# A change to a kernel

A Trainium2 kernel in raw Bass. Each change is traced through the code before it is run; then its result is given, and at the end why.

## The inputs

From the reference program:

~~~python
kernel_name = 'mk_adaln_ffn_d1_seqx_r2_4e4282'
~~~

The reference program's inputs, by name, type and shape:

~~~text
x: float32 [8, 512, 512]
cond_256: float32 [8, 128]
L0_cond_q_right: float32 [4, 128]
L0_cond_spectral_gate: float32 [1, 1, 1, 128]
L0_ffn_gate_w: float32 [8, 512]
L0_ffn_w1: float32 [8, 512, 512]
L0_ffn_w2: float32 [8, 512, 512]
~~~

## The kernel

This version passes the check below. Parts that the changes do not touch are left out, as marked.

~~~python
import numpy as np
from contextlib import ExitStack
import concourse.bass as bass
from concourse import mybir
FP32 = mybir.dt.float32
F32R = mybir.dt.float32r
FP16 = mybir.dt.float16
U32 = mybir.dt.uint32
I32 = mybir.dt.int32
ALU = mybir.AluOpType
ACT = mybir.ActivationFunctionType
AX = mybir.AxisListType
P = 128
B, T_SEQ, D = 8, 512, 512
N = B * T_SEQ
NT = N // P
E, F = 8, 512
CAP = N // E
C4 = D // P
F4 = F // P
S4 = CAP // P
LAST = E - 1
TG = 512
NG = N // TG
TPG = TG // P
# ... lines 26 to 33 stand in the diff
ZW = 3 * E
UNASSIGNED = 16.0
SPARE = CAP
NEPS = 1e-8
THRESHOLD = 0.9
KEY_ULP = 2.0 ** -23
ABOVE = 2.0 ** -24 * (1 + 2.0 ** -20)
G8, G9 = 2.0 ** -8, 2.0 ** -9
WIDTH, WIDTH1 = 0.25, 0.125
BINS = ([(0.0, 0.0 - G9)] + [(31 * k * G8, 31 * k * G8 - G9) for k in range(1, 8)]
        + [(1.25, 1.5 - G9), (447 * G8, 447 * G8 - G9), (2.25, 682 * G8), (745 * G8, 745 * G8 - G9), (3.375, 3.75 - G9),
# ... lines 45 to 51 stand in the diff
NL = TL * E
def table(*columns):
    spans, at = {}, 0
    for name, width in columns:
        spans[name] = (at, at + width)
# ... lines 57 to 66 stand in the diff
NQ = QS + 32
SA = [[1, -1, -1, -1], [1, 1, -1, 1], [1, 1, 1, -1], [1, -1, 1, 1]]
SB = [[1, 1, 1, 1], [-1, 1, -1, 1], [-1, 1, 1, -1], [-1, -1, 1, 1]]
def build(nc, xt_d, x_d, small_d, w1_d, w2_d, cf_d, cg_d, ca_d, ch_d, out_d):
    probs_d = nc.dram_tensor("probs_scratch", (N * ZW, 1), FP32, kind="Internal").ap()
    ctx = ExitStack()
    with ctx:
        ctx.enter_context(nc.allow_low_precision(reason="counts up to 256 are exact in float16"))
        def sb(name, shape, dt=FP32):
            return ctx.enter_context(nc.sbuf_tensor(name, shape, dt))
        def sem(name):
            return ctx.enter_context(nc.semaphore(name))
        cf = sb("cf", [P, NCF])
        cg = sb("cg", [P, NCG])
        ca = sb("ca", [P, NCA], FP16)
        ch = sb("ch", [P, NCH], FP16)
        small = sb("small", [P, NQ])
        cfv = lambda k: cf[:, CF[k][0]:CF[k][1]]
        cgv = lambda k: cg[:, CG[k][0]:CG[k][1]]
        cav = lambda k: ca[:, CA[k][0]:CA[k][1]]
        chv = lambda k: ch[:, CH[k][0]:CH[k][1]]
# ... lines 88 to 95 left out
        region = sb("region", [P, XRING * C4 * TG])
        xt = region[:, :].rearrange("p (r c n) -> p r c n", r=XRING, c=C4 // 2)
        probs = sb("probs", [P, NT, ZW])
        key = sb("key", [P, NT, E])
        cent = sb("cent", [P, 2, TPG * 2, E])
        key16 = sb("key16", [P, TPG * 2, E], FP16)
        rmax = sb("rmax", [P, 2, TPG * 2])
# ... lines 103 to 120 stand in the diff
        incl = sb("incl", [P, E, 2, NT], FP16)
        rows = sb("rows", [P, E, 2, NR], FP16)
        begin = sb("begin", [P, E, 2])
        after = [sb(f"after{i}", [P, 2, CAP], FP16) for i in range(2)]
        before_slot = sb("before_slot", [P, S4, NT], FP16)
# ... lines 126 to 141 left out
        hf = sb("hf", [P, 2, CAP])
# ... lines 143 to 145 left out
        ysb = sb("ysb", [P, S4, D])
        warm = sb("warm", [P, 1])
        ahead = xg[0][:, 0, :].bitcast(FP16)[:, 0:2 * TPG * 2 * E * (E - 1)].rearrange("p (b t e k) -> p b t e k", b=2, e=E, k=E - 1)
        mass = xg[0][:, 1, 0:TPG * 2 * E * (E - 1)].rearrange("p (t e k) -> p t e k", e=E, k=E - 1)
# ... lines 150 to 155 stand in the diff
        vbank = bank[6][:, 0:S4 * NR].rearrange("p (s r) -> p s r", r=NR)
        x0bank = lambda s, js: bank[5 if js.start else (0, 1, 4, 5)[s]][:, :].rearrange("p (c n) -> p c n", c=C4)
        pbank, lbank, rbank, nbank = bank[1:3], [bank[0], bank[3]], bank[4:6], bank[7]
        fbank, kbank, cbank, obank, dbank = [bank[i] for i in (0, 3, 4, 5)], bank[6], bank[1:3], bank[3], bank[7]
        HALF = CAP // 2
# ... lines 161 to 168 stand in the diff
        w2_in = sem("w2_in")
        out_base, probs_out = sem("out_base"), sem("probs_out")
        squares, roots = sem("squares"), sem("roots")
        rot_ready, diag_ready, fold_mm = sem("rot_ready"), sem("diag_ready"), sem("fold_mm")
        gate_folded, parts_mm, parts_ev, logits_mm = sem("gate_folded"), sem("parts_mm"), sem("parts_ev"), sem("logits_mm")
        dve_step, blank_ready = sem("dve_step"), sem("blank_ready")
# ... lines 175 to 181 stand in the diff
            sem(n) for n in ("incl_ready", "off_mm", "rows_mm", "rows_ready", "begin_ready"))
        after_ready, v_mm, gath_ready, slots_ready = (sem(n) for n in ("after_ready", "v_mm", "gath_ready", "slots_ready"))
        xg_in = [[sem(f"xg_in{b}{i}") for i in range(S4)] for b in range(2)]
        score_in = [sem(f"score_in{i}") for i in range(2)]
        xt_mm, x_hi, x_lo = sem("xt_mm"), sem("x_hi"), sem("x_lo")
        w1_term, w1_rot, w1_hi, w1_lo = sem("w1_term"), sem("w1_rot"), sem("w1_hi"), sem("w1_lo")
        w2_hi, w2_lo = sem("w2_hi"), sem("w2_lo")
        h_mm, h_act, h_hi, h_lo = sem("h_mm"), sem("h_act"), sem("h_hi"), sem("h_lo")
        y_mm, y_ev = sem("y_mm"), sem("y_ev")
        added = [sem(f"added{i}") for i in range(S4)]
# ... lines 192 to 237 left out
        def _(pool):
# ... lines 239 to 248 left out
            def gather_scores(e):
                pool.wait_ge(slots_ready, e + 1)
# ... lines 251 to 255 left out
            def scatter(e, s):
# ... lines 257 to 260 left out
                pool.indirect_dma_start(out_d, bass.IndirectOffsetOnAxis(scat[:, e, s:s + 1], 0), ysb[:, s, :], None,
                                        compute_op=ALU.add if e < LAST else ALU.bypass).then_inc(added[s], 16)
            def gather_sums():
                pool.wait_ge(xt_mm, X0 + C4 * (LAST - 1))
                for k in range(S4):
                    pool.wait_ge(added[k], 16 * LAST)
# ... lines 267 to 272 stand in the diff
            gather_scores(0)
            for e in range(E):
# ... lines 275 to 285 left out
        def _(act):
# ... lines 287 to 293 left out
            def w1_high(e, j):
                act.wait_ge(w1_rot, C4 * e + j + 1)
                if e >= 2:
                    act.wait_ge(h_mm, F4 * (e - 1))
                nc.scalar.activation(w1h[e % 2][:, j, :], w1rot[:, j, :], ACT.Copy).then_inc(w1_hi, 1)
            def w2_high(e):
                act.wait_ge(w2_in, 16 * (e + 1))
                if e >= 2:
                    act.wait_ge(y_mm, S4 * (e - 1))
                nc.scalar.activation(w2h[e % 2][:, :, :], w2raw[:, :, :], ACT.Copy).then_inc(w2_hi, 1)
# ... lines 304 to 330 left out
            def diagonal(j):
# ... lines 332 to 334 left out
                for i in range(C4):
                    last = nc.scalar.activation(diag[:, j * C4 + i, :], cfv("ident"), ACT.Copy, scale=rot[:, j, i:i + 1])
                last.then_inc(diag_ready, 1)
            def part_out(c):
# ... lines 339 to 341 left out
                nc.scalar.activation(parts[:, c % 2, :], pbank[c % 2][:, 0:2 * P], ACT.Copy).then_inc(parts_ev, 1)
# ... lines 343 to 345 left out
            def w1_folded(j):
                act.wait_ge(fold_mm, j + 1)
# ... lines 348 to 399 stand in the diff
                    w1_high(1, 1)
# ... lines 401 to 412 stand in the diff
                    continue
                if more:
                    w1_high(e + 1, 1)
                    w1_first(e + 1, 2)
                hidden(e, 3)
                if more:
                    x_high(e + 1, 0)
# ... lines 420 to 429 stand in the diff
                    if e + 2 < E:
                        w1_first(e + 2, 0)
                    y_out(e, 3)
        @block.vector
        def _(dve):
            steps = [0]
            def then(ins):
                steps[0] += 1
                ins.then_inc(dve_step, 1)
                dve.wait_ge(dve_step, steps[0])
            def rotate_w1(e, j):
                dst = w1rot[:, j, :]
                dve.wait_ge(w1_term, C4 * (e - 1) + j + 1)
                for i in range(1, C4):
                    ins = nc.vector.scalar_tensor_tensor(dst, w1raw[:, e % 2, i, :], rot[:, j, i:i + 1], dst,
# ... lines 445 to 452 left out
            def w2_low(e):
                dve.wait_ge(w2_hi, e + 1)
                nc.vector.tensor_tensor(w2l[e % 2][:, :, :], w2raw[:, :, :], w2h[e % 2][:, :, :].bitcast(FP32),
                                        ALU.subtract).then_inc(w2_lo, 1)
            def x_low(e, j):
                dve.wait_ge(x_hi, X0 + C4 * (e - 1) + j + 1)
                nc.vector.tensor_tensor(xl[:, j, :], xbank[j][:, :], xh[:, j, :].bitcast(FP32),
                                        ALU.subtract).then_inc(x_lo, 1)
            def x_low0(s):
                for done, js in zip(X0_DONE[s], X0_PARTS[s]):
                    dve.wait_ge(x_hi, done)
                    last = nc.vector.tensor_tensor(xl[:, js, s * P:(s + 1) * P], x0bank(s, js)[:, js],
                                                   xh[:, js, s * P:(s + 1) * P].bitcast(FP32), ALU.subtract)
                last.then_inc(x_lo, 1)
            def h_low(e, f):
                n = F4 * e + f
                dve.wait_ge(h_hi, n + 1)
                nc.vector.tensor_tensor(tiled(hl, e, f), paired(hf[:, n % 2, :], e), tiled(hh, e, f).bitcast(FP32),
                                        ALU.subtract).then_inc(h_lo, 1)
            def slots_after(e):
                if e < 2:
# ... lines 474 to 480 stand in the diff
                    for m in range(2):
                        last = nc.vector.tensor_scalar(after[e % 2][:, m, cs], chv("iota")[:, cs], first[:, m:m + 1], None, ALU.is_ge)
                    last.then_inc(after_ready, 1)
            def rows_of_slots(e, s0, s1):
                then(nc.vector.tensor_tensor(before_slot[:, s0:s1, :], vbank[:, s0:s1, 0:NT],
                                             cgv("slot")[:, s0:s1].unsqueeze(2).to_broadcast([P, s1 - s0, NT]), ALU.is_le))
                then(nc.vector.tensor_reduce(tabg[:, s0:s1], before_slot[:, s0:s1, :], AX.X, ALU.add))
                nc.vector.tensor_tensor(gath[:, e, s0:s1], tabg[:, s0:s1], vbank[:, s0:s1, NT], ALU.add).then_inc(gath_ready, 1)
            def slot_tables(e):
                dve.wait_ge(v_mm, e + 2)
                rows_of_slots(e, *((S4 // 2, S4) if e == 0 else (0, S4)))
                then(nc.vector.tensor_tensor(tabf[:, :], tabg[:, :], vbank[:, :, NT], ALU.add))
                then(nc.vector.tensor_scalar(tabg[:, :], tabf[:, :], float(N - 1), None, ALU.min))
                nc.vector.tensor_scalar(pidx[:, e, :], tabg[:, :], float(ZW), float(e), ALU.mult, ALU.add)
                then(nc.vector.scalar_tensor_tensor(tabx[:, :], tabf[:, :], float(N), cgv("slot"), ALU.is_ge, ALU.mult))
                nc.vector.tensor_tensor(scat[:, e, :], tabf[:, :], tabx[:, :], ALU.add).then_inc(slots_ready, 1)
            def count_tokens(e0, e1, edges=tb):
                w = e1 - e0
                flat = lambda x: x[:, e0:e1].rearrange("p e m t -> p (e m t)")
                for m, op in enumerate((ALU.is_lt, ALU.is_equal)):
                    ins = nc.vector.tensor_tensor(mask[:, e0:e1, m, :], key[:, :, e0:e1].rearrange("p t e -> p e t"),
                                                  edges[:, e0:e1].unsqueeze(2).to_broadcast([P, w, NT]), op)
                then(ins)
                nc.vector.tensor_tensor_scan(flat(incl), seg[:, 0:w * 2 * NT], flat(mask), 0.0, ALU.mult,
                                             ALU.add).then_inc(incl_ready, 1)
# ... lines 506 to 541 left out
            def assign(c):
# ... lines 543 to 557 left out
                nc.vector.tensor_scalar(left[:, :, :], csum[:, :, :], THRESHOLD, UNASSIGNED, ALU.is_ge,
                                        ALU.mult).then_inc(prob_ready, 1)
                dve.wait_ge(prob_ready, c + 1)
            def order_keys(c):
                b, w, sl = c % 2, TPG * 2, slice(*CHUNKS[c])
# ... lines 563 to 568 left out
                if c >= 2:
                    dve.wait_ge(lev_mm, c - 1)
            def key_levels(c, h):
                ts = slice(h * TPG, (h + 1) * TPG)
                nc.vector.tensor_tensor(lev[c % 2][:, ts].rearrange("p t (l e) -> p t l e", e=E),
                                        cav("levels").rearrange("p (l e) -> p l e", e=E).unsqueeze(1).to_broadcast([P, TPG, TL, E]),
# ... lines 575 to 580 stand in the diff
            for c in range(len(CHUNKS)):
                assign(c)
                order_keys(c)
                key_levels(c, 0)
                if c + 1 < len(CHUNKS):
                    centre(c + 1)
# ... lines 587 to 682 stand in the diff
                if more:
                    rotate_w1(e + 1, 3)
                    x_low(e + 1, 2)
# ... lines 686 to 691 stand in the diff
                if s == 0:
                    dve.wait_ge(score_in[LAST % 2], 16 * S4 * (LAST // 2 + 1))
                dve.wait_ge(added[s], 16 * LAST)
                dve.wait_ge(xg_in[E % 2][s], 16 * (E // 2 + 1))
                nc.vector.scalar_tensor_tensor(ysb[:, s, :], ybank[n % 2][:, :], score[:, LAST % 2, s:s + 1], xg[E % 2][:, s, :],
                                               ALU.mult, ALU.add).then_inc(y_ev, 1)
# ... lines 698 to 700 left out
        def _(pe):
            ident = cfv("ident")
# ... lines 703 to 709 stand in the diff
                    if e == 0 and s % 2 == 0:
                        pe.wait_ge(after_ready, 1 + s // 2)
                    if e == 0 and s == 2:
                        last.then_inc(v_mm, 1)
                        keep_clock(2, cbank[1])
                        pe.wait_ge(gath_ready, 1)
                    for m in range(2):
                        last = nc.tensor.matmul(vbank[:, s, :], after[e % 2][:, m, s * P:(s + 1) * P], rows[:, e, m, :],
                                                start=(m == 0), stop=(m == 1))
                last.then_inc(v_mm, 1)
            def transpose_x(e, chunks):
                for s in range(S4):
                    pe.wait_ge(xg_in[e % 2][s], 16 * (e // 2 + 1))
                for j in chunks:
                    if j == 0:
# ... lines 725 to 730 stand in the diff
                        last = nc.tensor.transpose(xbank[j][:, s * P:(s + 1) * P], xg[e % 2][:, s, j * P:(j + 1) * P], ident)
                    last.then_inc(xt_mm, 1)
            def transpose_x0(s):
                pe.wait_ge(xg_in[0][s], 16)
                for js in X0_PARTS[s]:
                    for j in range(C4)[js]:
                        last = nc.tensor.transpose(x0bank(s, js)[:, j, :], xg[0][:, s, j * P:(j + 1) * P], ident)
                    last.then_inc(xt_mm, 1)
            def keep_clock(n, spare, blank=None):
                at, row = (cav("ones"), chv("iota")) if blank is None else (blank[:, 0:P], blank)
                for _ in range(n):
                    nc.tensor.matmul(spare[:, :], at, row, start=True, stop=True)
# ... lines 743 to 746 left out
            def layer1(e, f):
                if f == 0:
                    pe.wait_ge(w1_lo, C4 * (e + 1))
# ... lines 750 to 759 left out
                for j in range(C4):
                    if f == 0:
                        pe.wait_ge(x_lo, C4 * e + j + 1)
                    last = nc.tensor.matmul(dst, w1h[e % 2][:, j, fs], xl[:, j, :], start=False, stop=(j == C4 - 1))
# ... lines 764 to 771 stand in the diff
                if n >= 2:
                    pe.wait_ge(h_act, n - 1)
                ns = slice(HALF * (n // 2), HALF * (n // 2 + 1))
                for i in range(2):
                    f = 2 * (n % 2) + i
# ... lines 777 to 782 stand in the diff
                        nc.tensor.matmul(dst, w1l[0][:, j, fs], xh[:, j, ns], start=False, stop=False)
                    if n % 2 == 0 and i == 0:
                        pe.wait_ge(x_lo, S4 // 2 * (1 + n // 2))
                    for j in range(C4):
                        last = nc.tensor.matmul(dst, w1h[0][:, j, fs], xl[:, j, ns], start=False, stop=(j == C4 - 1))
                last.then_inc(h_mm, 1)
# ... lines 789 to 823 left out
            def count_ahead(c):
                pe.wait_ge(ahead_ready, c + 1)
                for k in range(E - 1):
                    last = nc.tensor.matmul(rbank[c % 2][:, 0:TPG * 2 * E], cav("same"), ahead[:, c % 2, :, :, k],
                                            start=(k == 0), stop=(k == E - 2))
                last.then_inc(rank_mm, 1)
# ... lines 830 to 841 left out
            def folds(q0, q1):
                for q in range(q0, q1):
                    fold(q // C4, q % C4)
# ... lines 845 to 848 left out
            for c in range(len(CHUNKS)):
# ... lines 850 to 857 left out
                if c in (1, 3):
                    count_ahead(c - 1)
# ... lines 860 to 862 left out
                if c == 2:
# ... lines 864 to 894 stand in the diff
                starts_out = starts_of(n, e0, e1)
# ... lines 896 to 915 stand in the diff
            keep_clock(1, cbank[1])
            for e in range(E):
                if e == 0:
# ... lines 919 to 936 stand in the diff
                if e == 0:
                    layer2(e, 1)
                if e + 1 < E:
# ... lines 940 to 945 stand in the diff
    cg = np.zeros((P, NCG), np.float32)
    ca = np.zeros((P, NCA), np.float16)
# ... lines 948 to 965 stand in the diff
    ca[:, slice(*CA["levels"])] = np.repeat([at for at, _ in BINS[1:]], E)[None]
    ch[:, slice(*CH["iota"])] = np.arange(CAP)[None]
    above = p[:, None] == p[None] - 1
    corner = (p[:, None] == P - 1) & (p[None] == 0)
    ch[:, slice(*CH["diff"])] = np.eye(P) - above
    ch[:, slice(*CH["shift"])] = above
    ch[:, slice(*CH["nwrap"])] = -1.0 * corner
# ... lines 973 to 979 stand in the diff
    import concourse.bacc as bacc
    from concourse.bass_utils import run_bass_kernel_spmd
    rows = np.concatenate([np.asarray(x).reshape(N, D), np.zeros((P, D), np.float32)])
    xt = np.ascontiguousarray(rows[0:N].reshape(P, NG // 2, 2, TPG, 2, C4 // 2, P).transpose(1, 4, 6, 5, 3, 2, 0))
# ... lines 984 to 987 left out
    signs = np.broadcast_to(np.concatenate([np.ravel(SA), np.ravel(np.transpose(SB))]).astype(np.float32), (P, 32))
    small = np.ascontiguousarray(np.concatenate(
        [cond, right, np.asarray(L0_cond_spectral_gate).reshape(P, 1), cond[:, xor.ravel()], right[:, xor.ravel()], gw, signs],
        axis=1))
    w1 = np.ascontiguousarray(np.asarray(L0_ffn_w1).reshape(E, F, C4, P).transpose(0, 3, 2, 1))
    w2 = np.ascontiguousarray(np.asarray(L0_ffn_w2).reshape(E, D, F4, P).transpose(0, 3, 2, 1))
    cf, cg, ca, ch = shape_constants()
# ... lines 995 to 1003 left out
~~~

## The check

Each version is built for the chip and then run in the instruction-level simulator with its race detector on. The run must end, and the outputs must be finite and agree with the reference within bounds. A version can fail by a data race, a semaphore race, a deadlock, NaN or inf, wrong values, a read of memory that it has not written, or a refusal by the build. The simulator fills memory that was never written with NaN and refuses most reads of bytes that still belong to an earlier tile.

## Change 1, to the kernel above

~~~diff
--- before.py
+++ after.py
@@ -26,8 +26,10 @@
 CHUNKS = ((0, 8), (8, 16), (16, 24), (24, 32))
 GW = 32
 XRING = 4
-KV, KA = 4, 3
-KT = KV + KA
+SETS, SE = 2, E // 2
+KP = 2
+KC = 4
+KT = KP * KC
 ROUNDS = 7
 TC = P // E
 NR = NT + 1
@@ -45,7 +47,7 @@
            (4.375, 1228 * G8), (5.375, 1493 * G8), (6.375, 1755 * G8), (7.375, 2015 * G8), (8.5, 8.5 - WIDTH)])
 TL = len(BINS) - 1
 SPLIT = 1.25
-EARLY = 13 * N // 16
+EARLY = 11 * N // 16
 X0_PARTS = ((slice(0, C4),), (slice(0, 2), slice(2, C4)), (slice(0, C4),), (slice(0, C4),))
 X0_DONE = ((1,), (2, 3), (4,), (5,))
 X0 = X0_DONE[-1][-1]
@@ -57,10 +59,10 @@
         at += width
     return spans, at
 CF, NCF = table(("ident", P))
-CG, NCG = table(("sel", E), ("slot", S4), ("start", KT), ("need", KT), ("step", ROUNDS * KT), ("offset", ROUNDS * KT),
-                ("tops", NL))
+CG, NCG = table(("sel", E), ("slot", S4), ("first", SETS * KC), ("second", SETS * KC), ("need", SETS * KT),
+                ("step", ROUNDS * SETS * KC), ("delta", ROUNDS * SETS * KC), ("tops", TL * SE))
 CA, NCA = table(("same", P), ("ones", P), ("levels", NL))
-CH, NCH = table(("iota", CAP), ("chunks", P), ("lower", P), ("diff", P), ("shift", P), ("nwrap", P), ("wrap", P),
+CH, NCH = table(("iota", CAP), ("chunks", KP * P), ("lower", P), ("diff", P), ("shift", P), ("nwrap", P), ("wrap", P),
                 ("rowbase", 2))
 QA, QB, QG = 13, 29, 45
 QS = QG + E * C4
@@ -103,18 +105,18 @@
         rsum = sb("rsum", [P, 2, TPG * 2])
         csum = sb("csum", [P, TPG * 2, E])
         left = sb("left", [P, TPG * 2, E])
-        below = sb("below", [P, NL])
-        top = sb("top", [P, 1])
-        keys = sb("keys", [P, N // TC])
-        hits = region[:, 0:KT * N // TC // 2].bitcast(FP16).rearrange("p (k n) -> p k n", k=KT)
-        base = sb("base", [P, 2, KT])
-        thr = sb("thr", [P, 2, KT])
-        nxt = sb("nxt", [P, KT])
-        cnt = sb("cnt", [P, 2, KT], FP16)
+        below = sb("below", [P, TL, SE])
+        level_counts = sb("level_counts", [P, NL])
+        top = sb("top", [P, SETS])
+        keys = sb("keys", [P, SETS, N // TC])
+        hits = region[:, S4 * D:S4 * D + KC * N // TC // 2].bitcast(FP16).rearrange("p (k n) -> p k n", k=KC)
+        thr = sb("thr", [P, 2, KC])
+        nxt = sb("nxt", [P, KC])
+        cnt = sb("cnt", [P, 2, KC], FP16)
         passed = sb("passed", [P, KT])
         best = sb("best", [P, 1])
         edge = sb("edge", [P, 2])
-        scale = sb("scale", [P, 3])
+        scale = sb("scale", [P, SETS, 3])
         tb = sb("tb", [P, E])
         mask = sb("mask", [P, E, 2, NT], FP16)
         seg = sb("seg", [P, E * 2 * NT], FP16)
@@ -150,6 +152,7 @@
         lev = [sb("lev", [P, TPG * 2, NL], FP16)[:, :, :],
                xg[0][:, 2:4, :].rearrange("p s d -> p (s d)").bitcast(FP16)[:, 0:TPG * 2 * NL].rearrange("p (t l) -> p t l", l=NL)]
         parts = hf[:, :, 0:2 * P]
+        spread = [hf[:, q, 2 * P:4 * P].rearrange("p (t k e) -> p t k e", k=KP, e=SE) for q in range(SETS)]
         diag = ysb[:, :, :].rearrange("p s d -> p (s d)").rearrange("p (q c) -> p q c", c=P)
         bank = [ctx.enter_context(nc.psum_tensor(f"bank{i}", [P, 512], FP32)) for i in range(8)]
         xbank, hbank, ybank = [bank[i] for i in (0, 1, 7, 0)], bank[2:4], bank[4:6]
@@ -161,8 +164,16 @@
         halved = lambda a, n: a[:, 2 * (n % 2):2 * (n % 2) + 2, HALF * (n // 2):HALF * (n // 2 + 1)]
         tiled = lambda a, e, n: halved(a, n) if e == 0 else a[:, n, :]
         paired = lambda a, e: a.rearrange("p (f n) -> p f n", f=2) if e == 0 else a
-        starts_of = lambda n, e0, e1: (obank[:, 0:2 * (e1 - e0)] if n == 0 else
-                                       dbank[:, 512 - 2 * (e1 - e0):512]).rearrange("p (e m) -> p e m", m=2)
+        starts_of = lambda n, e0, e1: (obank[:, 0:2 * (e1 - e0)], dbank[:, 504:504 + 2 * (e1 - e0)],
+                                       kbank[:, 192:192 + 2 * (e1 - e0)])[n].rearrange("p (e m) -> p e m", m=2)
+        steps_of = lambda n, w: (dbank, dbank, kbank[:, 256:512])[n][:, 0:2 * w * NT].rearrange("p (e m t) -> p e m t", m=2, t=NT)
+        edges_of = lambda q: kbank[:, 160:160 + SE]
+        set_keys = [kbank[:, 0:N // TC], kbank[:, N // TC:2 * N // TC]]
+        set_counts = lambda q, r: (cbank[r % 2][:, 0:KT] if q == 0 else
+                                   (dbank[:, 400 + KT * (r % 2):400 + KT * (r % 2 + 1)] if r in (0, 1, 4, 5) else
+                                    kbank[:, 176:176 + KT]))
+        first_thr = lambda q, r: cgv("first")[:, KC * q:KC * (q + 1)] if r == 0 else thr[:, r % 2, :]
+        done = lambda q, r: ROUNDS * q + r + 1
         small_in, cf_in, cg_in, ca_in, ch_in = (sem(n) for n in ("small_in", "cf_in", "cg_in", "ca_in", "ch_in"))
         xt_in = [sem(f"xt_in{i}") for i in range(XRING)]
         w1_in = [sem(f"w1_in{i}") for i in range(2)]
@@ -175,7 +186,7 @@
         centred, exped, prob_ready = sem("centred"), sem("exped"), sem("prob_ready")
         ahead_ready, rank_mm = sem("ahead_ready"), sem("rank_mm")
         lev_ready, lev_mm = sem("lev_ready"), sem("lev_mm")
-        key_ready, key_mm = sem("key_ready"), sem("key_mm")
+        spread_ready, key_ready, key_mm, keys_out = [sem(f"spread_ready{q}") for q in range(SETS)], sem("key_ready"), sem("key_mm"), sem("keys_out")
         thr_ready, cnt_v, cnt_a, cnt_mm = sem("thr_ready"), sem("cnt_v"), sem("cnt_a"), sem("cnt_mm")
         base_ready, tb_mm = sem("base_ready"), sem("tb_mm")
         incl_ready, off_mm, rows_mm, rows_ready, begin_ready = (
@@ -267,6 +278,14 @@
                 for s in range(S4):
                     pool.indirect_dma_start(xg[E % 2][:, s, :], None, out_d,
                                             bass.IndirectOffsetOnAxis(scat[:, LAST, s:s + 1], 0)).then_inc(xg_in[E % 2][s], 16)
+            def spread_keys(q, t0, t1):
+                nc.gpsimd.tensor_copy(spread[q][:, t0:t1], key[:, t0:t1, SE * q:SE * (q + 1)].unsqueeze(2).to_broadcast(
+                    [P, t1 - t0, KP, SE])).then_inc(spread_ready[q], 1)
+            for c in range(len(CHUNKS) - 1):
+                pool.wait_ge(key_ready, c + 1)
+                spread_keys(0, *CHUNKS[c])
+            pool.wait_ge(key_ready, len(CHUNKS))
+            spread_keys(1, 0, NT)
             gather_x(0)
             gather_x(1)
             pool.wait_ge(probs_out, 16)
@@ -348,52 +367,72 @@
                 nc.scalar.activation(w1rot[:, j, :], fbank[j][:, :], ACT.Copy).then_inc(w1_rot, 1)
             def rows_out(n, e0, e1):
                 act.wait_ge(rows_mm, n + 1)
-                w = e1 - e0
-                nc.scalar.activation(rows[:, e0:e1, :, 0:NT],
-                                     dbank[:, 0:2 * w * NT].rearrange("p (e m t) -> p e m t", m=2, t=NT),
-                                     ACT.Copy).then_inc(rows_ready, 1)
-                if n == 1:
+                nc.scalar.activation(rows[:, e0:e1, :, 0:NT], steps_of(n, e1 - e0), ACT.Copy).then_inc(rows_ready, 1)
+                if n >= 1:
                     nc.scalar.activation(begin[:, e0:e1], starts_of(n, e0, e1), ACT.Copy).then_inc(begin_ready, 1)
+            def signs(q, r, cols):
+                act.wait_ge(thr_ready, done(q, r))
+                if q + r >= 2:
+                    act.wait_ge(cnt_mm, done(q, r) - 2)
+                for c in cols:
+                    last = nc.scalar.activation(hits[:, c, :], keys[:, q, :], ACT.Sign, bias=first_thr(q, r)[:, c:c + 1],
+                                                accum_out=cnt[:, r % 2, c:c + 1])
+                if cols[-1] == KC - 1:
+                    last.then_inc(cnt_a, 1)
             for c in range(len(CHUNKS)):
                 part_out(c)
                 exp(c)
                 if c < 2:
                     diagonal(2 * c)
                     diagonal(2 * c + 1)
+            act.wait_ge(cg_in, 16)
             for r in range(ROUNDS):
-                act.wait_ge(thr_ready, r + 1)
-                if r >= 2:
-                    act.wait_ge(cnt_mm, r - 1)
-                for k in range(KV, KT):
-                    last = nc.scalar.activation(hits[:, k, :], keys[:, :], ACT.Sign, bias=thr[:, r % 2, k:k + 1],
-                                                accum_out=cnt[:, r % 2, k:k + 1])
-                last.then_inc(cnt_a, 1)
-                if r % 2 == 1:
-                    w1_folded(r // 2)
-                elif r >= 2:
+                signs(0, r, (2, 3))
+                if r == 0:
+                    act.wait_ge(lev_mm, len(CHUNKS))
+                    nc.scalar.activation(level_counts[:, :], nbank[:, 0:NL], ACT.Copy).then_inc(keys_out, 1)
+                elif r == 1:
+                    act.wait_ge(key_mm, 2)
+                    act.wait_ge(thr_ready, 1)
+                    nc.scalar.activation(keys[:, 1, :], set_keys[1], ACT.Copy).then_inc(keys_out, 1)
+                elif r in (2, 4):
+                    w1_folded(r // 2 - 1)
+                elif r in (3, 5):
                     w1_high(0, r // 2 - 1)
+            signs(1, 0, (0, 1, 2, 3))
+            rows_out(0, 0, 2)
+            w1_folded(2)
+            w1_high(0, 2)
+            w2_high(0)
+            signs(1, 1, (0, 1, 2, 3))
             w1_folded(3)
             w1_high(0, 3)
-            rows_out(0, 0, 2)
-            w2_high(0)
             nc.scalar.activation(warm[:, :], cfv("ident")[:, 0:1], ACT.Gelu)
             x_high0(0)
             x_high0(1)
+            signs(1, 2, (0, 1, 2, 3))
             for e in range(E):
                 more = e + 1 < E
                 hidden(e, 0)
                 if e == 0:
                     x_high0(2)
                     x_high0(3)
-                    rows_out(1, 2, E)
+                    rows_out(1, 2, SE)
                     w1_first(1, 0)
+                if e == 2:
+                    rows_out(2, SE, E)
                 if more:
                     w1_first(e + 1, 1)
+                if e == 1:
+                    signs(1, 5, (0, 1))
                 hidden(e, 1)
                 if more:
                     w1_high(e + 1, 0)
+                if e == 1:
+                    signs(1, 5, (2, 3))
                 hidden(e, 2)
                 if e == 0:
+                    signs(1, 3, (0, 1, 2, 3))
                     hidden(0, 3)
                     x_high(1, 0)
                     x_high(1, 1)
@@ -401,12 +440,14 @@
                     w1_first(1, 2)
                     w1_first(1, 3)
                     y_out(0, 0)
+                    signs(1, 4, (0, 1))
                     w1_high(1, 2)
                     x_high(1, 2)
                     x_high(1, 3)
                     y_out(0, 1)
                     w1_high(1, 3)
                     w2_high(1)
+                    signs(1, 4, (2, 3))
                     y_out(0, 2)
                     w1_first(2, 0)
                     y_out(0, 3)
@@ -420,10 +461,14 @@
                     x_high(e + 1, 1)
                     w1_first(e + 1, 3)
                     w1_high(e + 1, 2)
+                    if e == 1:
+                        signs(1, 6, (0, 1))
                     y_out(e, 0)
                     x_high(e + 1, 2)
                     x_high(e + 1, 3)
                     w1_high(e + 1, 3)
+                    if e == 1:
+                        signs(1, 6, (2, 3))
                     y_out(e, 1)
                     w2_high(e + 1)
                     y_out(e, 2)
@@ -474,7 +519,7 @@
                     dve.wait_ge(off_mm, 1)
                     first = starts_of(0, 0, 2)[:, e]
                 else:
-                    dve.wait_ge(begin_ready, 1)
+                    dve.wait_ge(begin_ready, 1 if e < SE else 2)
                     dve.wait_ge(v_mm, e)
                     first = begin[:, e]
                 for cs in (slice(0, HALF), slice(HALF, CAP)) if e == 0 else (slice(0, CAP),):
@@ -575,6 +620,10 @@
                                         key16[:, ts, :].unsqueeze(2).to_broadcast([P, TPG, TL, E]), ALU.is_gt).then_inc(lev_ready, 1)
             def close_keys(c):
                 sl = slice(*CHUNKS[c])
+                if c == len(CHUNKS) - 1:
+                    again = lambda x: x[:, :, 0:SE].unsqueeze(2).to_broadcast([P, TPG * 2, KP, SE])
+                    nc.vector.tensor_tensor(spread[0][:, sl], again(key[:, sl]), again(left), ALU.max).then_inc(spread_ready[0], 1)
+                    dve.wait_ge(spread_ready[0], len(CHUNKS))
                 nc.vector.tensor_tensor(key[:, sl], key[:, sl], left[:, :, :], ALU.max).then_inc(key_ready, 1)
                 dve.wait_ge(key_ready, c + 1)
             centre(0)
@@ -587,96 +636,141 @@
                 key_levels(c, 1)
                 close_keys(c)
                 dve.wait_ge(lev_ready, 2 * (c + 1))
-            table = lambda k, r: cgv(k)[:, r * KT:(r + 1) * KT]
+            def table(k, q, r=0, n=KC):
+                at = n * (r * SETS + q)
+                return cgv(k)[:, at:at + n]
+            def find_top(q, counts):
+                of_set = counts.rearrange("p (l e) -> p l e", e=E)[:, :, SE * q:SE * (q + 1)]
+                then(nc.vector.scalar_tensor_tensor(below[:, :, :], of_set, float(CAP),
+                                                    cgv("tops").rearrange("p (l e) -> p l e", e=SE), ALU.is_lt, ALU.mult,
+                                                    accum_out=top[:, q:q + 1]))
+                then(nc.vector.tensor_scalar(scale[:, q, 0:1], top[:, q:q + 1], SPLIT, -2.0, ALU.is_ge, ALU.add))
+            def scale_keys(q, raw):
+                nc.vector.tensor_scalar(keys[:, q, :], raw, top[:, q:q + 1], scale[:, q, 0:1], ALU.subtract,
+                                        ALU.mult).then_inc(thr_ready, 1)
+            def scale_back(q):
+                nc.vector.tensor_scalar(scale[:, q, 1:2], scale[:, q, 0:1], 3.0, -0.5 if q == 0 else 0.5, ALU.add, ALU.mult)
+                nc.vector.tensor_scalar(scale[:, q, 2:3], scale[:, q, 0:1], 3.0, -0.5 * KEY_ULP, ALU.add, ALU.mult)
+            def count_passed(q, r):
+                dve.wait_ge(cnt_mm, done(q, r))
+                then(nc.vector.scalar_tensor_tensor(passed[:, :], set_counts(q, r), 0.0, table("need", q, 0, KT), ALU.add,
+                                                    ALU.is_ge, accum_out=best[:, :]))
+            def next_thr(q, r):
+                ahead_of = table("second", q) if r == 0 else nxt[:, :]
+                nc.vector.scalar_tensor_tensor(thr[:, (r + 1) % 2, :], table("step", q, r), best[:, :], ahead_of, ALU.mult,
+                                               ALU.add).then_inc(thr_ready, 1)
+                dve.wait_ge(thr_ready, done(q, r + 1))
+            def move_on(q, r):
+                there = nc.vector.tensor_tensor(nxt[:, :], thr[:, (r + 1) % 2, :], table("delta", q, r), ALU.add)
+                if r + 2 == ROUNDS:
+                    then(there)
+                    nc.vector.tensor_scalar(edge[:, 0:1], nxt[:, 0:1], scale[:, q, 1:2], top[:, q:q + 1], ALU.mult, ALU.add)
+            def close_edge(q):
+                nc.vector.scalar_tensor_tensor(edge[:, 1:2], scale[:, q, 2:3], best[:, :], edge[:, 0:1],
+                                               ALU.mult, ALU.add).then_inc(base_ready, 1)
+            def step_set(q, r):
+                count_passed(q, r)
+                if r + 1 < ROUNDS:
+                    next_thr(q, r)
+                    move_on(q, r)
+                else:
+                    close_edge(q)
             dve.wait_ge(cg_in, 16)
-            nc.vector.tensor_copy(base[:, 0, :], cgv("start"))
-            nc.vector.tensor_tensor(thr[:, 0, :], cgv("start"), table("offset", 0), ALU.add)
             dve.wait_ge(lev_mm, len(CHUNKS))
-            then(nc.vector.scalar_tensor_tensor(below[:, :], nbank[:, 0:NL], float(CAP), cgv("tops"), ALU.is_lt, ALU.mult,
-                                                accum_out=top[:, :]))
+            find_top(0, nbank[:, 0:NL])
             dve.wait_ge(key_mm, 1)
-            then(nc.vector.tensor_scalar(scale[:, 0:1], top[:, :], SPLIT, -2.0, ALU.is_ge, ALU.add))
-            nc.vector.tensor_scalar(keys[:, :], kbank[:, 0:N // TC], top[:, 0:1], scale[:, 0:1], ALU.subtract,
-                                    ALU.mult).then_inc(thr_ready, 1)
+            scale_keys(0, set_keys[0])
             dve.wait_ge(thr_ready, 1)
             for r in range(ROUNDS):
-                now, new = r % 2, (r + 1) % 2
                 if r >= 2:
                     dve.wait_ge(cnt_mm, r - 1)
-                for k in range(KV):
-                    last = nc.vector.tensor_scalar(hits[:, k, :], keys[:, :], thr[:, now, k:k + 1], None, ALU.is_ge, ALU.add,
-                                                   accum_out=cnt[:, now, k:k + 1])
+                for c in (0, 1):
+                    last = nc.vector.tensor_scalar(hits[:, c, :], keys[:, 0, :], first_thr(0, r)[:, c:c + 1], None, ALU.is_ge,
+                                                   ALU.add, accum_out=cnt[:, r % 2, c:c + 1])
                 last.then_inc(cnt_v, 1)
                 if r == 0:
-                    nc.vector.tensor_scalar(scale[:, 1:2], scale[:, 0:1], 3.0, -0.5, ALU.add, ALU.mult)
-                    nc.vector.tensor_scalar(scale[:, 2:3], scale[:, 0:1], 3.0, -0.5 * KEY_ULP, ALU.add, ALU.mult)
+                    scale_back(0)
                 else:
-                    then(nc.vector.scalar_tensor_tensor(base[:, now, :], table("step", r - 1), best[:, :], base[:, new, :],
-                                                        ALU.mult, ALU.add))
+                    move_on(0, r - 1)
+                if r == 2:
+                    dve.wait_ge(keys_out, 2)
+                    find_top(1, level_counts[:, :])
+                if r == 4:
+                    scale_back(1)
+                count_passed(0, r)
                 if r + 1 < ROUNDS:
-                    nc.vector.tensor_tensor(nxt[:, :], base[:, now, :], table("offset", r + 1), ALU.add)
+                    next_thr(0, r)
                 else:
-                    nc.vector.tensor_scalar(edge[:, 0:1], base[:, now, 0:1], scale[:, 1:2], top[:, 0:1], ALU.mult, ALU.add)
-                dve.wait_ge(cnt_mm, r + 1)
-                then(nc.vector.scalar_tensor_tensor(passed[:, :], cbank[now][:, 0:KT], 0.0, cgv("need"), ALU.add,
-                                                    ALU.is_ge, accum_out=best[:, :]))
-                if r + 1 < ROUNDS:
-                    nc.vector.scalar_tensor_tensor(thr[:, new, :], table("step", r), best[:, :], nxt[:, :], ALU.mult,
-                                                   ALU.add).then_inc(thr_ready, 1)
-                    dve.wait_ge(thr_ready, r + 2)
-                else:
-                    nc.vector.scalar_tensor_tensor(edge[:, 1:2], scale[:, 2:3], best[:, :], edge[:, 0:1],
-                                                   ALU.mult, ALU.add).then_inc(base_ready, 1)
+                    close_edge(0)
+            scale_keys(1, keys[:, 1, :])
             w1_low(0, 0, 1)
             dve.wait_ge(tb_mm, 1)
             dve.wait_ge(ch_in, 16)
-            count_tokens(0, 2, kbank)
-            nc.vector.tensor_copy(tb[:, :], kbank[:, 0:E])
+            count_tokens(0, 2, edges_of(0))
+            nc.vector.tensor_copy(tb[:, 0:SE], edges_of(0))
             nc.vector.tensor_copy(rows[:, :, :, NT], chv("rowbase").unsqueeze(1).to_broadcast([P, E, 2])).then_inc(rows_ready, 1)
             slots_after(0)
             dve.wait_ge(v_mm, 1)
             rows_of_slots(0, 0, S4 // 2)
             w1_low(0, 1, 2)
             slot_tables(0)
+            step_set(1, 0)
             slots_after(1)
             w1_low(0, 2, 3)
             slot_tables(1)
+            step_set(1, 1)
             w1_low(0, 3, C4)
             x_low0(0)
             x_low0(1)
-            count_tokens(2, E)
+            count_tokens(2, SE)
             w2_low(0)
             for e in range(E):
                 more, later = e + 1 < E, e + 2 < E
                 if e >= 1:
                     w2_low(e)
+                if e == 2:
+                    dve.wait_ge(tb_mm, 2)
+                    nc.vector.tensor_copy(tb[:, SE:E], edges_of(1)).then_inc(dve_step, 1)
+                    steps[0] += 1
+                    dve.wait_ge(dve_step, steps[0])
+                    count_tokens(SE, E)
                 if e >= 1 and more:
                     rotate_w1(e + 1, 0)
-                if e >= 1 and later:
+                if e >= 1 and later and e != 2:
                     slots_after(e + 2)
+                if e == 1:
+                    step_set(1, 4)
                 h_low(e, 0)
                 if e == 0:
                     x_low0(2)
                     x_low0(3)
+                    step_set(1, 2)
                     slots_after(2)
                     rotate_w1(1, 0)
                 elif more:
                     rotate_w1(e + 1, 1)
                 h_low(e, 1)
-                if later:
+                if e == 2:
+                    slots_after(4)
+                elif later:
                     slot_tables(e + 2)
                 if e == 0:
                     rotate_w1(1, 1)
                 h_low(e, 2)
+                if e == 1:
+                    step_set(1, 5)
                 if e == 0:
                     h_low(0, 3)
                     x_low(1, 0)
                     x_low(1, 1)
+                    step_set(1, 3)
                     rotate_w1(1, 2)
                 elif more:
                     rotate_w1(e + 1, 2)
                 if e >= 1:
                     h_low(e, 3)
+                if e == 2:
+                    slot_tables(4)
                 if e >= 1 and more:
                     x_low(e + 1, 0)
                     x_low(e + 1, 1)
@@ -686,6 +780,8 @@
                     x_low(e + 1, 3)
                 if more:
                     w1_low(e + 1, 0, C4)
+                if e == 1:
+                    step_set(1, 6)
             def y_sum(s):
                 n = S4 * LAST + s
                 dve.wait_ge(y_mm, n + 1)
@@ -703,7 +799,7 @@
             def slot_rows(e):
                 if e >= 1:
                     pe.wait_ge(after_ready, e + 2)
-                pe.wait_ge(rows_ready, 2 if e < 2 else 3)
+                pe.wait_ge(rows_ready, 2 + (e + 2) // 4)
                 if e >= 1:
                     pe.wait_ge(slots_ready, e)
                 for s in range(S4):
@@ -725,6 +821,8 @@
                         pe.wait_ge(x_lo, C4 * e)
                     elif j == 2 and e == 1:
                         pe.wait_ge(rows_ready, 3)
+                    elif j == 2 and e == 2:
+                        pe.wait_ge(thr_ready, done(1, 6))
                     elif j == 3:
                         pe.wait_ge(x_lo, C4 * e + 1)
                     for s in range(S4):
@@ -764,8 +862,6 @@
                 last.then_inc(h_mm, 1)
             def layer1_half(n):
                 if n == 0:
-                    pe.wait_ge(w1_lo, C4)
-                if n == 0:
                     pe.wait_ge(x_hi, X0_DONE[1][0])
                 if n == 2:
                     pe.wait_ge(x_hi, X0)
@@ -777,6 +873,8 @@
                     fs = slice(f * P, (f + 1) * P)
                     dst = hbank[n % 2][:, i * HALF:(i + 1) * HALF]
                     for j in range(C4):
+                        if n == 0 and i == 0:
+                            pe.wait_ge(w1_lo, j + 1)
                         if n == 0 and i == 0 and j == 2:
                             pe.wait_ge(x_hi, X0_DONE[1][1])
                         nc.tensor.matmul(dst, w1h[0][:, j, fs], xh[:, j, ns], start=(j == 0), stop=False)
@@ -864,31 +962,43 @@
                     count_ahead(c - 1)
                 logits_by_token(c)
             count_levels(2)
-            keep_clock(7, kbank, blank)
-            count_ahead(3)
+            keep_clock(1, kbank, blank)
             pe.wait_ge(diag_ready, C4)
             pe.wait_ge(w1_in[0], 16)
             pe.wait_ge(centred, len(CHUNKS) - 1)
-            folds(0, 2)
+            folds(0, 1)
+            count_ahead(3)
+            folds(1, 3)
             count_levels(3)
-            def turn_keys(h):
-                pe.wait_ge(key_ready, 2 * (h + 1))
-                return nc.tensor.transpose(kbank[:, h * P:(h + 1) * P],
-                                           key[:, h * TC:(h + 1) * TC, :].rearrange("p t e -> p (t e)"), ident)
+            def turn_keys(q):
+                pe.wait_ge(spread_ready[q], len(CHUNKS) if q == 0 else 1)
+                for h in range(2):
+                    last = nc.tensor.transpose(set_keys[q][:, h * P:(h + 1) * P],
+                                               spread[q][:, h * TC:(h + 1) * TC].rearrange("p t k e -> p (t k e)"), ident)
+                last.then_inc(key_mm, 1)
+            def count_keys(q, r):
+                if q == 0:
+                    pe.wait_ge(cnt_v, r + 1)
+                pe.wait_ge(cnt_a, done(q, r))
+                for k in range(KP):
+                    last = nc.tensor.matmul(set_counts(q, r)[:, k * KC:(k + 1) * KC], chv("chunks")[:, k * P:(k + 1) * P],
+                                            cnt[:, r % 2, :], start=True, stop=True)
+                last.then_inc(cnt_mm, 1)
+            def spread_edge(q):
+                pe.wait_ge(base_ready, q + 1)
+                nc.tensor.matmul(edges_of(q), edge[:, 1:2].to_broadcast([P, P]), cgv("sel")[:, 0:SE],
+                                 start=True, stop=True).then_inc(tb_mm, 1)
             turn_keys(0)
-            turn_keys(1).then_inc(key_mm, 1)
             pe.wait_ge(ch_in, 16)
             for r in range(ROUNDS):
-                folds(2 + 2 * r, 4 + 2 * r)
-                pe.wait_ge(cnt_v, r + 1)
-                pe.wait_ge(cnt_a, r + 1)
-                nc.tensor.matmul(cbank[r % 2][:, 0:KT], chv("chunks"), cnt[:, r % 2, :],
-                                 start=True, stop=True).then_inc(cnt_mm, 1)
+                folds(3 if r == 0 else 4 + r, 5 + r)
+                if r == 0:
+                    pe.wait_ge(key_mm, 1)
+                    turn_keys(1)
+                count_keys(0, r)
             keep_clock(2, nbank)
-            pe.wait_ge(base_ready, 1)
-            nc.tensor.matmul(kbank[:, 0:E], edge[:, 1:2].to_broadcast([P, P]), cgv("sel"),
-                             start=True, stop=True).then_inc(tb_mm, 1)
-            keep_clock(4, nbank)
+            spread_edge(0)
+            folds(11, 12)
             def count_before(n, e0, e1):
                 pe.wait_ge(incl_ready, n + 1)
                 w = e1 - e0
@@ -896,20 +1006,22 @@
                 ends = incl[:, e0:e1, :, NT - 1]
                 nc.tensor.matmul(starts_out, chv("lower"), ends, start=True, stop=False)
                 nc.tensor.matmul(starts_out[:, :, 1], cav("ones"), ends[:, :, 0], start=False, stop=True).then_inc(off_mm, 1)
-                steps_out = dbank[:, 0:2 * w * NT].rearrange("p (e m t) -> p e m t", m=2, t=NT)
+                steps_out = steps_of(n, w)
                 ends = incl[:, e0:e1, :, NT - 1:NT].to_broadcast([P, w, 2, NT])
                 nc.tensor.matmul(steps_out, chv("diff"), incl[:, e0:e1], start=True, stop=False)
                 nc.tensor.matmul(steps_out, chv("shift"), ends, start=False, stop=False)
                 nc.tensor.matmul(steps_out[:, :, 1, :], chv("nwrap"), incl[:, e0:e1, 0, :], start=False, stop=False)
                 nc.tensor.matmul(steps_out[:, :, 1, :], chv("wrap"), ends[:, :, 0, :],
                                  start=False, stop=True).then_inc(rows_mm, 1)
-            pe.wait_ge(w1_rot, C4)
             count_before(0, 0, 2)
             keep_clock(1, cbank[1])
             slot_rows(0)
-            keep_clock(9, cbank[1])
+            pe.wait_ge(rows_ready, 2)
+            count_keys(1, 0)
+            folds(12, 16)
             slot_rows(1)
-            keep_clock(5, cbank[1])
+            count_keys(1, 1)
+            keep_clock(2, cbank[1])
             transpose_x0(0)
             keep_clock(3, cbank[1])
             transpose_x0(1)
@@ -919,18 +1031,28 @@
                     layer1_half(0)
                     transpose_x0(2)
                     transpose_x0(3)
-                    count_before(1, 2, E)
+                    count_before(1, 2, SE)
+                    count_keys(1, 2)
                     layer1_half(1)
                     layer1_half(2)
                     slot_rows(2)
                     layer1_half(3)
+                    count_keys(1, 3)
                 else:
                     layer1(e, 0)
+                    if e == 1:
+                        count_keys(1, 4)
+                    if e == 2:
+                        count_before(2, SE, E)
                     layer1(e, 1)
-                    if e + 2 < E:
+                    if e + 2 < E and e != 2:
                         slot_rows(e + 2)
                     layer1(e, 2)
                     layer1(e, 3)
+                    if e == 1:
+                        count_keys(1, 5)
+                    if e == 2:
+                        slot_rows(4)
                 if e + 1 < E:
                     transpose_x(e + 1, (0, 1))
                 layer2(e, 0)
@@ -940,6 +1062,10 @@
                     transpose_x(e + 1, (2, 3))
                 for s in range(2 if e == 0 else 1, S4):
                     layer2(e, s)
+                    if e == 1 and s == 2:
+                        count_keys(1, 6)
+                    if e == 1 and s == 3:
+                        spread_edge(1)
 def shape_constants():
     p = np.arange(P)
     cf = np.zeros((P, NCF), np.float32)
@@ -948,18 +1074,24 @@
     ch = np.zeros((P, NCH), np.float16)
     cf[:, slice(*CF["ident"])] = np.eye(P)
     cg[:, slice(*CG["sel"])] = p[:, None] == np.arange(E)[None]
-    k = np.arange(KT)
-    act = k >= KV
-    sign = np.where(act, -1.0, 1.0)
     lead = WIDTH1 - G9
     tops = np.array([o + WIDTH1 - lead if at < SPLIT else o + WIDTH - 2 * lead for at, o in BINS])
-    cg[:, slice(*CG["start"])] = -2 * lead * sign
-    cg[:, slice(*CG["need"])] = np.where(act, 2.0 * CAP - N, CAP)
-    for r in range(ROUNDS):
-        step = WIDTH * float(KT + 1) ** -(r + 1)
-        cg[:, CG["step"][0] + r * KT:CG["step"][0] + (r + 1) * KT] = sign * step
-        cg[:, CG["offset"][0] + r * KT:CG["offset"][0] + (r + 1) * KT] = sign * ((k + 1) * step - act * KEY_ULP / 2)
-    cg[:, slice(*CG["tops"])] = np.repeat(np.diff(tops), E)[None] * (np.arange(NL)[None] % E == p[:, None] % E)
+    column = np.arange(KC)
+    taker = np.stack([column >= KC // 2, column >= 0])
+    sign = np.where(taker, -1.0, 1.0)
+    member, part = p % SE, p % KT // SE
+    rank = column[None, :] * KP + part[:, None] + 1
+    step = [WIDTH * float(KT) ** -(r + 1) for r in range(ROUNDS)]
+    offset = np.stack([sign * (rank[:, None, :] * w - taker * KEY_ULP / 2) for w in step], axis=1)
+    start = np.broadcast_to(-2 * lead * sign, (P, SETS, KC))
+    need = np.where(np.tile(taker, (1, KP)), 2.0 * CAP - N, CAP)
+    cg[:, slice(*CG["first"])] = (start + offset[:, 0]).reshape(P, -1)
+    cg[:, slice(*CG["second"])] = (start + offset[:, 1]).reshape(P, -1)
+    cg[:, slice(*CG["need"])] = need.reshape(1, -1)
+    cg[:, slice(*CG["step"])] = np.broadcast_to(np.stack([sign * w for w in step]).reshape(1, -1), (P, ROUNDS * SETS * KC))
+    delta = np.concatenate([offset[:, 2:] - offset[:, 1:-1], -offset[:, -1:], offset[:, 0:1]], axis=1)
+    cg[:, slice(*CG["delta"])] = delta.reshape(P, -1)
+    cg[:, slice(*CG["tops"])] = np.repeat(np.diff(tops), SE)[None] * (np.arange(SE * TL)[None] % SE == member[:, None])
     cg[:, slice(*CG["slot"])] = p[:, None] + np.arange(S4)[None] * P
     ca[:, slice(*CA["same"])] = np.eye(P)
     ca[:, slice(*CA["ones"])] = 1
@@ -973,7 +1105,8 @@
     ch[:, slice(*CH["wrap"])] = corner
     ch[:, CH["rowbase"][0]] = NT * (p > 0)
     ch[:, CH["rowbase"][0] + 1] = np.where(p > 0, NT, -NT * (P - 1))
-    ch[:, slice(*CH["chunks"])] = p[:, None] % E == p[None] % E
+    same = member[:, None] == member[None]
+    ch[:, slice(*CH["chunks"])] = np.concatenate([same & (part == i)[:, None] for i in range(KP)], axis=1)
     ch[:, slice(*CH["lower"])] = p[:, None] < p[None]
     return cf, cg, ca, ch
 def kernel(x, cond_256, L0_cond_q_right, L0_cond_spectral_gate, L0_ffn_gate_w, L0_ffn_w1, L0_ffn_w2):
~~~

### Trace

1. Hunks in order.
   - Constants: SETS=2, SE=4, KP=2, KC=4, KT=8; EARLY changes; new tables.
   - SBUF: `keys` per set, `hits` moved inside `region`, `level_counts`, and `spread` over `hf` columns 256:512.
   - PSUM: views of `kbank` (bank 6), `dbank` (bank 7), `cbank` (banks 1, 2).
   - Semaphores: `spread_ready[q]`, `keys_out`.
   - Pool: spread copies ahead of `gather_x(0)`.
   - ACT: `signs`, with folds, highs and `rows_out` moved.
   - DVE: `begin_ready` counts, `close_keys`, search helpers, set 1 steps spread through experts 0 and 1.
   - PE: `rows_ready` formula, a wait on `thr_ready` in `transpose_x`, per-j `w1_lo` waits, reordered folds, `turn_keys`, `count_keys`, three `count_before` calls. `pe.wait_ge(w1_rot, C4)` is removed.
   - Host tables rebuilt.

2. Shapes. N/TC = 256, so `set_keys` are columns 0:256 and 256:512 of bank 6. A spread is 32*2*4 = 256 columns of `hf`, clear of `parts`. `hits` needs 4*256/2 = 512 fp32 columns, 2048:2560 of 8192. `steps_of(2,4)` needs 2*4*32 = 256, which fits 256:512. `vbank` ends at 4*33 = 132, below 160. Edges 160:164, counts 176:184 and starts 192:200 are disjoint. Apart from `xt`, what else lives in `region` is left out. In bytes these fit.

3. Does `spread_ready[0]` reach 4 unambiguously? Pool adds 3 after `key_ready` 1, 2 and 3; DVE adds 1 in the last `close_keys`. DVE and PE both wait for 4, the full total. Pool depends only on `key_ready`, already at 3, so no cycle forms. Set 1 has one increment and PE waits for 1. The Pool copy is SBUF to SBUF.

4. `thr_ready` counts. `scale_keys(0)` gives 1, `next_thr` for r=0..5 gives 2..7, `scale_keys(1)` gives 8, and set 1 ends at 14. `done(1,0)`=8 and `done(1,6)`=14 match. `cnt_mm`: 7 for set 0, 8..14 for set 1. Can `signs(1,0)` overwrite `cnt[:,0]` too early, as q+r=1 skips the wait? It needs `thr_ready` 8, issued after DVE saw `cnt_mm` 7, which closes it.

5. Row counts. `rows_ready` gets ACT 1 and DVE 1, then 3 and 4. `slot_rows` waits 2,2,3,3,3,3,4,4 for e=0..7. In expert 2, ACT `rows_out(2)` follows `hidden(2,0)`, PE `count_before(2)` follows `layer1(2,0)`, and DVE reaches `count_tokens(4,8)` before `h_low(2,0)`, needing `tb_mm` 2 from the end of PE expert 1. No cycle appears in the printed lines. `slots_after(4)` after `h_low(2,1)` and `slot_rows(4)` after `layer1(2,3)` also agree.

6. Set 1 counts in bank 7. `count_keys(1,0)` follows `pe.wait_ge(rows_ready, 2)`, so ACT has read the rows. `count_before(1,...)` waits `incl_ready` 2, which follows `step_set(1,1)` on DVE. `transpose_x(2, (2,3))` waits `thr_ready` 14, after the r=5 counts were read. These close.

7. Bank 6. PE runs `pe.wait_ge(key_mm, 1)` and then `turn_keys(1)` into 256:512, while DVE reads 0:256 in `scale_keys(0)` after `key_mm` 1. `key_mm` is PE's own increment, so does anything hold PE for DVE's read? `spread_ready[1]` comes from Pool after `key_ready`, earlier than that read; nothing printed orders the pair. The Trainium skill's PSUM page says two engines in one bank and quadrant at once collide even at disjoint columns. In time, `folds(3, 5)` stands between, so overlap is unlikely, but it is a hazard. The count `count_keys(1,3)` in bank 6 has a similar loose relation to DVE's `slot_tables(2)` reads.

8. The removed `pe.wait_ge(w1_rot, C4)` held PE until ACT had copied all four fold banks. `fbank` is banks 0, 3, 4, 5, so each later writer needs a new closer.
   - Bank 3: `count_before(0)` writes `obank`. ACT did `w1_folded(1)` at r=4, before `signs(0,6)`; PE waited `cnt_a` 7. Closed.
   - Bank 0: `transpose_x0(0)`. `w1_folded(0)` ran at r=2. Closed.
   - Bank 4: `w1_folded(2)` precedes `signs(1,1)`, and PE waits `cnt_a` 9 in `count_keys(1, 1)`. Closed for later users.
   - Bank 5: `w1_folded(3)` runs `nc.scalar.activation(w1rot[:, j, :], fbank[j][:, :], ACT.Copy)` immediately after `signs(1, 1, (0, 1, 2, 3))`, hence after the increment that makes `cnt_a` 9.

9. Who writes bank 5 next on PE? After `count_keys(1, 1)` come `keep_clock(2, cbank[1])`, `transpose_x0(0)`, `keep_clock(3, cbank[1])` and `transpose_x0(1)`. X0_PARTS[1] is (0:2, 2:4). For the second part `x0bank` gives `bank[5 if js.start ...]`, that is bank 5, columns 256:512. ACT's copy reads columns 0:512 of bank 5, so the same bytes are involved.

10. Is there another edge? `transpose_x0` waits only `xg_in[0][s]`. That gather was issued by Pool from the slots of expert 0, which DVE made before `signs(1,1)`; the `gather_x` body is left out, but a wait there on `w1_rot` 4 would have no visible purpose. `slot_rows(1)` waits `after_ready` 3, `rows_ready` 2 and `slots_ready` 1, all earlier. `w1_lo` and `x_hi` waits come in `layer1_half(0)`, after the transposes. `cnt_a` 9 is ACT's last signal to PE beforehand, and it precedes the copy. So ACT's read of bank 5 and PE's write have no order. If PE runs ahead, `w1rot` also gets transposed x.

11. Remaining places. The per-j `w1_lo` waits reach 4 before the low terms and match DVE increments 1..4. The tables: rank = column*2+part+1 covers 1..8, steps are WIDTH/8^(r+1), and `delta` index 5 is minus the last offset, as `edge` requires. ACT's need 2*CAP−N = −3072 suits Sign sums. No wrong value stands out.

12. Weighing: counts and layouts hold, and no deadlock is found. The strongest fault is step 10, a same-byte write after read in bank 5 exposed by the removed wait; step 7's bank-level pair comes earlier but at disjoint columns. Both are the same class. The forecast is a report from the race detector; doubt remains.

Verdict before the run: it fails with a data race (chance of passing: 27 in 100).

### Result

The version failed with a data race.

~~~text
PsumBankConflict: PSUM bank conflict (core 0): DVE READ(bank6) and the earlier PE WRITE(bank6) both use PSUM bank 6, partitions 0-31, and nothing orders them: the earlier instruction is PE instruction #159 and engine DVE is only synchronized with PE instructions through #155.
Prior Instruction I-2153 :  PE Matmult out=[dt.float32@bank6_set+384:[[512, 128], [1, 128]]] in=[dt.float32@cf_set:[[128, 128], [1, 128]], dt.float32@hf_set+896:[[1024, 128], [1, 128]]] start_tensor_calc=True stop_tensor_calc=True is_transpose=True tile_size=(128, 128) tile_position=(0, 0)  update:S[key_mm]++1
Current Instruction I-1317 : DVE TensorScalarPtr wait:S[key_mm]>=1 out=[dt.float32@keys_set:[[512, 128], [1, 256]]] in=[dt.float32@bank6_set:[[512, 128], [1, 256]], dt.float32@top_set:[[2, 128], [1, 1]], dt.float32@scale_set:[[6, 128], [1, 1]]] op0=AluOpType.subtract reverse0=False op1=AluOpType.mult reverse1=False apply_transpose=False is_tensor_scalar_addr=False is_scalar_tensor_tensor=False is_tensor_tensor_scan=False negate_second_output=False  update:S[thr_ready]++1
~~~

## Trying a fix

Step 7: PE #159 is the second transpose of `turn_keys(1)`, bank 6 columns 384:512; DVE, synchronized through #155, is in `scale_keys(0)`. PE needs `thr_ready` 1. Two like gaps also close: step 10's `w1_rot`, and `slots_ready` 3 before `count_keys(1, 3)`.

~~~diff
--- before.py
+++ after.py
@@ -994,5 +994,5 @@
                 folds(3 if r == 0 else 4 + r, 5 + r)
                 if r == 0:
-                    pe.wait_ge(key_mm, 1)
+                    pe.wait_ge(thr_ready, 1)
                     turn_keys(1)
                 count_keys(0, r)
@@ -1025,4 +1025,5 @@
             transpose_x0(0)
             keep_clock(3, cbank[1])
+            pe.wait_ge(w1_rot, C4)
             transpose_x0(1)
             keep_clock(1, cbank[1])
@@ -1038,4 +1039,5 @@
                     slot_rows(2)
                     layer1_half(3)
+                    pe.wait_ge(slots_ready, 3)
                     count_keys(1, 3)
                 else:
~~~

`thr_ready` 1 follows DVE's bank 6 read and needs only `key_mm` 1, already issued. `w1_rot` 4 needs folds that PE issued before, and `slots_ready` 3 needs `v_mm` 4 from the earlier `slot_rows(2)`, so no cycle appears. The main risk is a second fault in left-out lines, likely the use of `region` beside the moved `hits`, or a value error in the new tables. Chance of passing: 77 in 100.

The patched version passed the check.

The run confirms that the three waits together pass, not the two added ones singly; nothing ran on a chip. The patch cures the fault. It gives up `turn_keys(1)` beside the DVE read, and holds `transpose_x0(1)` and `count_keys(1, 3)` back. The `w1_rot` gap rests on the left-out `gather_x` body. The forecast's "needs only `key_mm` 1" is false: DVE first waits for `cg_in` 16 and `lev_mm` 4 too, both without a cycle.

## Why change 1 failed

The deciding rule is the checker's, as its message states it: two engines that use one PSUM bank and the same partitions must be ordered. The Trainium skill's PSUM page agrees, disjoint columns included, and says that an actual overlap raises `PSUM_COLLISION` and mostly gives the reader wrong data, so a chip could return wrong values. Before the change both transposes preceded the single `key_mm` increment for which DVE waited.

The trace in hindsight. Step 7 decided it.

Loose in step 7: "earlier than that read". It holds for `key_ready`, which DVE increments before the read, but not for `spread_ready[1]`: the Pool copy and the DVE read are unordered. Step 12's "The strongest fault is step 10" ranks a later pair over the one reported.

Step 5's row counts "3,3,3,3" hold, and `slot_rows(4)` is still safe with 3: its `after_ready` 6 follows `begin_ready` 2, which ACT raises after the rows.

Step 7's second doubt holds by the code: `step_set(1, 2)` precedes `slot_tables(2)`, so `cnt_a` 11 does not cover its bank 6 reads. The patched version adds `slots_ready` 3 before `count_keys(1, 3)`.

Step 10's bank 5 pair is likely real, though it rests on the left-out `gather_x` body. The patched version closes it with `pe.wait_ge(w1_rot, C4)` before `transpose_x0(1)`. The failing run stopped earlier and the passing run had all three waits, so neither pair was shown by a run.

To carry over. When a change adds a PE write to a PSUM bank that another engine still reads, check that a chain of waits, direct or through other engines, puts the write after that read or the read after that write; a wait by PE on its own increment does not hold it for the reader, and disjoint columns in the same partitions do not help.
